# A change to a kernel

A Trainium2 kernel in raw Bass. Each change is traced through the code before it is run; then its result is given, and at the end why.

## The inputs

The reference program's inputs, by name, type and shape:

~~~text
x: float32 [8, 512, 256]
cond_1024: float32 [8, 256]
L0_cond_router_w: float32 [8, 256]
L0_cond_router_t_w: float32 [8, 256]
L0_cond_router_bias: float32 [8]
L0_cond_sw1: float32 [512, 256]
L0_cond_sw3: float32 [512, 256]
L0_cond_sw2: float32 [256, 512]
L0_cond_rw1: float32 [8, 128, 256]
L0_cond_rw2: float32 [8, 256, 128]
L1_cond_W1: float32 [256, 256]
L1_cond_b1: float32 [256]
L1_cond_W2: float32 [256, 256]
L1_cond_b2: float32 [256]
L2_cond_base_up: float32 [256, 256]
L2_cond_base_down: float32 [256, 256]
L2_cond_ln_gamma: float32 [256]
L2_cond_ln_beta: float32 [256]
L2_cond_W1: float32 [256, 256]
L2_cond_bias1: float32 [256]
L2_cond_W2: float32 [256, 8192]
L2_cond_bias2: float32 [8192]
L3_cond_Wxz: float32 [256, 256]
L3_cond_bxz: float32 [256]
L3_cond_Whz: float32 [256, 256]
L3_cond_bhz: float32 [256]
L3_cond_Wxr: float32 [256, 256]
L3_cond_bxr: float32 [256]
L3_cond_Whr: float32 [256, 256]
L3_cond_bhr: float32 [256]
L3_cond_Wxh: float32 [256, 256]
L3_cond_bxh: float32 [256]
L3_cond_Whh: float32 [256, 256]
L3_cond_bhh: float32 [256]
L3_cond_Whq: float32 [256, 256]
L3_cond_bhq: float32 [256]
~~~

## The kernel

This version passes the check below. Parts that the changes do not touch are left out, as marked.

~~~python
from contextlib import ExitStack
import numpy as np
import concourse.bass as bass
from concourse import mybir
ALU = mybir.AluOpType
ACT = mybir.ActivationFunctionType
F32 = mybir.dt.float32
BF16 = mybir.dt.bfloat16
F16 = mybir.dt.float16
U32 = mybir.dt.uint32
AX_X = mybir.AxisListType.X
AX_XY = mybir.AxisListType.XY
P = 128
B, T, D = 8, 512, 256
KC = D // P
TOK = P
STEPS = TOK // B
BLOCKS = T // STEPS
HS = 512
EXPERTS, HR = 8, 128
RANK = 8
BR = B * RANK
ADAPT = 4 * RANK * D
XPARTS = 3
HPARTS = 2
W_TOP, S_TOP = 14, 12
GATE_OPS = 13
Z, R, H = range(3)
EPS_GATE, EPS_LN = 1e-9, 1e-5
LEAST_PEAK = 2.0 ** -40
EXPONENT_BITS = 0x7F800000
def count(m, per, extra=0):
    return m[0] * (2 * per) + ((m[1] + 1) * per + extra)
# ... lines 34 to 39 left out
def build(nc, a, out):
    with ExitStack() as ctx:
        def sb(name, shape, dt=F32):
            return ctx.enter_context(nc.sbuf_tensor(name, shape, dt))
        def ps(name, shape=(P, 512), dt=F32):
            return ctx.enter_context(nc.psum_tensor(name, list(shape), dt))
        def sem(name):
            return ctx.enter_context(nc.semaphore(name))
# ... lines 48 to 56 left out
        l1w2 = sb("l1w2", [P, KC, D])
        l1b = sb("l1b", [P, 2, KC])
# ... lines 59 to 61 left out
        aw2 = sb("aw2", [P, KC, ADAPT])
        lnab = sb("lnab", [P, 3, KC])
        abias = sb("abias", [BR, 4, D])
        wx = sb("wx", [P, 3, KC, D])
        wh = sb("wh", [P, 3, KC, D])
        wrest = sb("wrest", [P, 3, KC, D])
# ... lines 68 to 79 stand in the diff
        condT = cond_tok[:, :, 0:B]
        cond = sb("cond", [B, D])
        tbias = sb("tbias", [P, EXPERTS])
        l1pre = sb("l1pre", [P, KC, B])
        l1sig = sb("l1sig", [P, KC, B])
        l1h = sb("l1h", [P, KC, B])
# ... lines 86 to 92 left out
        wrow = sb("wrow", [B, ADAPT])
        low = sb("low", [BR, 4, D])
        a2b1 = sb("a2b1", [P, 2, KC, BR])
# ... lines 96 to 115 left out
        pe_e = sb("pe_e", [P, 2, 4 * TOK])
        ge = sb("ge", [P, 2, 4 * TOK])
        x1 = sb("x1", [P, KC, TOK])
        x2 = sb("x2", [P, KC, TOK])
        g2 = sb("g2", [P, KC, TOK])
# ... lines 121 to 127 stand in the diff
        rhp = sb("rhp", [P, KC, HPARTS, B], F16)
        peak = sb("peak", [P, 4])
        peak4 = sb("peak4", [4, 1])
        peakd = sb("peakd", [4, 4])
        ones4 = sb("ones4", [4, P])
        power = sb("power", [P, 4])
        inv = sb("inv", [P, 4])
        wscale = sb("wscale", [P, 3])
        sscale = sb("sscale", [P, 1])
        xscale = sb("xscale", [P, 3])
# ... lines 138 to 141 left out
        rg = sb("rg", [P, KC, B])
        zg = sb("zg", [P, KC, B])
        zsum = sb("zsum", [P, KC, B])
        zh = sb("zh", [P, KC, B])
# ... lines 146 to 173 stand in the diff
        split_w, setup_pe, setup_act, setup_dve, wrow_dve, adapt_pe, lowT_pe, ready_dve = (
# ... lines 175 to 191 stand in the diff
                             "rh_low", "zsum_done", "zm_done", "fresh_done", "st_hi", "st_all", "st_low"))
        block = ctx.enter_context(nc.Block())
        def blocks(eng, body):
            body((0, 0), 0, False, True, True)
# ... lines 196 to 204 left out
        def _(sp):
# ... lines 206 to 216 left out
            for k in range(KC):
                sp.dma_start(aw2[:, k], a["aw2"][:, k], max_dma_last_dim=8192).then_inc(ad2_in, 16)
            sp.dma_start(down[:], a["down"]).then_inc(l2_in, 16)
            sp.dma_start(up[:], a["up"]).then_inc(l2_in, 16)
            for g in range(3):
                sp.dma_start(wx[:, g], a["wx"][g]).then_inc(wx_in, 16)
            sp.dma_start(wq[:], a["wq"]).then_inc(wq_in, 16)
            for i in range(4):
                sp.wait_ge(wrow_dve, 4 * (i + 1))
                for b in range(B):
                    src = wrow[b:b + 1, i * RANK * D:(i + 1) * RANK * D].rearrange("b (r d) -> b r d", r=RANK)
                    sp.dma_start(low[b * RANK:(b + 1) * RANK, i, :], src).then_inc(low_in, 16)
        @block.gpsimd
        def _(pool):
            pool.dma_start(xt[:, 0], a["xT"][:, :, 0:TOK]).then_inc(x_in[0], 16)
            pool.dma_start(ident[:], a["ident"]).then_inc(const_in, 16)
            pool.dma_start(iota[:], a["iota"]).then_inc(const_in, 16)
            pool.dma_start(own[:], a["own"]).then_inc(const_in, 16)
            pool.dma_start(rbias[:], a["rbias"].partition_broadcast(P)).then_inc(const_in, 16)
            pool.dma_start(xt[:, 1], a["xT"][:, :, TOK:2 * TOK]).then_inc(x_in[1], 16)
            for g in range(3):
                pool.dma_start(wh[:, g], a["wh"][g]).then_inc(rec_in, 16)
# ... lines 239 to 246 stand in the diff
            pool.wait_ge(setup_dve, 3)
            pool.tensor_tensor(lnv[:, 2:3], lnv[:, 0:1], lnv[:, 1:2], ALU.pow).then_inc(setup_pool, 1)
            def exp_scores(m):
                pool.wait_ge(score_in, count(m, 1))
                pool.tensor_tensor(expn[:], euler[:], score[:], ALU.pow).then_inc(score_exp, 1)
            pool.memset(euler[:], float(np.e)).then_inc(setup_pool, 1)
            pool.wait_ge(setup_pool, 2)
            exp_scores((0, 0))
            pool.wait_ge(scales_done, 1)
            for g in range(3):
                pool.tensor_scalar(wrest[:, g], wh[:, g], wscale[:, g:g + 1], None, ALU.mult).then_inc(split_w, 1)
# ... lines 258 to 263 stand in the diff
            def xcols(m):
                at = token_start(m)
                return at if type(at) is int else pool.snap(at)
            def load_x(at, par):
                pool.dma_start(xt[:, par], a["xT"][:, :, bass.ds(at, TOK)]).then_inc(x_in[par], 16)
            def store(m):
# ... lines 270 to 275 stand in the diff
            def body(m, par, has_y, has_l23, has_l0):
                if has_l0 and not (type(m[0]) is int and m[1] + 3 >= BLOCKS):
                    x_block = xcols(later(m, 3))
                    pool.wait_ge(x1_done, count(later(m, 1), 1))
# ... lines 280 to 288 left out
        def _(pe):
            def mm(o, w, x, start, stop):
                return pe.matmul(o, w, x, start=start, stop=stop, skip_group_check=True)
# ... lines 292 to 296 left out
            def up_chunks(ps_, w, par, chunks, done, last):
# ... lines 298 to 301 left out
                if last:
                    i.then_inc(done, 1)
            def spread_gates(m, ps_, experts, done, last):
                pe.wait_ge(gating, count(m, GATE_OPS))
                for e in experts:
                    i = mm(ps_[:, e % 4 * TOK:(e % 4 + 1) * TOK], comb[:, e:e + 1].to_broadcast([P, P]), ident[:],
                           True, True)
                if last:
                    i.then_inc(done, 1)
            def l0_out(half, kind, chunks, start=False, done=None):
# ... lines 312 to 315 left out
                if done is not None:
                    i.then_inc(done, 1)
            def mid_base(m):
                pe.wait_ge(x2_done, count(m, 1))
# ... lines 320 to 323 left out
            def low_in_rank(w, x, done):
                for k in range(KC):
                    i = mm(low_ps, a2b1[:, w, k], x[:, k], False, k == KC - 1)
                i.then_inc(done, 1)
            def mid_low(m):
                pe.wait_ge(um_done, count(m, 1))
                for half in range(KC):
                    i = mm(mid_ps[:, half], low[:, 3, half * P:(half + 1) * P], um[:], False, True)
                i.then_inc(mid_done, 1)
            def up_base(m):
                pe.wait_ge(g2_done, count(m, 1))
                for half in range(KC):
                    for k in range(KC):
                        mm(mid_ps[:, half], up[:, k, half * P:(half + 1) * P], g2[:, k], half == 0 and k == 0, False)
            def up_low(m):
                pe.wait_ge(vm_done, count(m, 1))
# ... lines 340 to 360 stand in the diff
                        i = mm(p_[:, half], whp[:, wpart, g, k, half * P:(half + 1) * P], view[:, k, part], False,
                               last is not None)
                if last is not None:
# ... lines 364 to 395 stand in the diff
                m1, m2 = later(m, 1), later(m, 2)
                if has_l0:
                    if s == 0:
                        scores(m2, par)
                    if s == 3:
                        up_chunks(A1, sw1, par, (2,), a1_done, False)
                    if s == 6:
                        up_chunks(A3, sw3, par, (3,), a3_done, True)
                    if s == 7:
                        up_chunks(E47, rw1, par, (4,), ex47_done, False)
                    if s == 8:
                        up_chunks(E47, rw1, par, (5,), ex47_done, False)
                    if s == 9:
                        pe.wait_ge(sa_done, count(m2, 1))
                        up_chunks(A1, rw1, par, (0,), ex03_done, False)
# ... lines 411 to 417 stand in the diff
                        l0_out(0, "s", (2, 3))
                    if s == 14:
                        l0_out(1, "s", (2, 3))
                    if s == 15:
                        pe.wait_ge(ge03_done, count(m2, 1))
# ... lines 423 to 432 left out
            def between_steps(m, par, s, has_y, has_l23, has_l0):
                m1, m2 = later(m, 1), later(m, 2)
                q = 1 - par
                if has_l23:
                    if s == 0:
                        mid_base(m1)
                    if s == 3:
# ... lines 440 to 454 stand in the diff
                    if s == 2:
                        up_chunks(A1, sw1, par, (0, 1), a1_done, False)
                    if s == 4:
                        up_chunks(A1, sw1, par, (3,), a1_done, True)
                        up_chunks(A3, sw3, par, (0,), a3_done, False)
                    if s == 5:
                        up_chunks(A3, sw3, par, (1, 2), a3_done, False)
                    if s == 8:
                        up_chunks(E47, rw1, par, (6, 7), ex47_done, True)
# ... lines 464 to 475 stand in the diff
                        pe.wait_ge(ge47_done, count(m2, 1))
                        l0_out(0, "r", (4, 5, 6, 7))
                    if s == 14:
                        l0_out(1, "r", (4, 5, 6, 7))
# ... lines 480 to 500 left out
            pe.wait_ge(ready_dve, 1)
            for k in range(KC):
                i = mm(E47[:, k * B:(k + 1) * B], cn[:, k * P:(k + 1) * P], ident[0:B, 0:B], True, True)
            i.then_inc(setup_pe, 1)
# ... lines 505 to 511 stand in the diff
            pe.wait_ge(ready_dve, 3)
            for half in range(KC):
                for k in range(KC):
                    i = mm(E5[:, half * B:(half + 1) * B], aw1[:, k, half * P:(half + 1) * P], cT[:, k],
                           k == 0, k == KC - 1)
            i.then_inc(setup_pe, 1)
            def l0_whole_a(m, par):
                scores(m, par)
# ... lines 520 to 530 stand in the diff
                l0_out(1, "s", (0, 1, 2, 3))
                pe.wait_ge(ge47_done, count(m, 1))
                l0_out(0, "r", (4, 5, 6, 7))
                l0_out(1, "r", (4, 5, 6, 7))
                pe.wait_ge(ge03_done, count(m, 1))
                l0_out(0, "r", (0, 1, 2, 3))
                l0_out(1, "r", (0, 1, 2, 3), done=l0_done)
# ... lines 538 to 553 stand in the diff
            l0_whole_b((0, 0), 0)
# ... lines 555 to 561 stand in the diff
            m0 = (0, 0)
            pe.wait_ge(l2_in, 32)
            mid_base(m0)
            low_in_rank(0, x2, u_done)
            l0_whole_a((0, 1), 1)
            mid_low(m0)
            up_base(m0)
# ... lines 569 to 583 stand in the diff
            y_out((0, BLOCKS - 1), 1)
        @block.scalar
        def _(act):
            def func(o, i, f, **kw):
                return act.activation(o, i, f, **kw)
            def tanh_a1(m):
                act.wait_ge(a1_done, count(m, 1))
                func(sig1[:], A1[:, :], ACT.Tanh, scale=0.5).then_inc(a1_sig, 1)
            def gelu_experts(m, group, p_, ready, done):
                act.wait_ge(ready, count(m, 1))
                func(pe_e[:, group], p_[:, :], ACT.Gelu).then_inc(done, 1)
# ... lines 595 to 618 stand in the diff
                    if s == 9:
                        gelu_experts(m2, 1, E47, ex47_done, pe47_done)
                    if s == 11:
                        gelu_experts(m2, 0, A1, ex03_done, pe03_done)
            tanh_scale = [act.alloc_register(f"tanh_scale{g}") for g in range(3)]
# ... lines 624 to 635 stand in the diff
            act.wait_ge(setup_pe, 5)
            for half in range(KC):
                i = func(ah[:, half], E5[:, half * B:(half + 1) * B], ACT.Gelu, bias=lnab[:, 2, half:half + 1])
            i.then_inc(setup_act, 1)
            act.wait_ge(setup_dve, 8)
            func(l1sig[:], l1pre[:], ACT.Tanh, scale=0.5).then_inc(setup_act, 1)
            m0, m1 = (0, 0), (0, 1)
            tanh_a1(m0)
            gelu_experts(m0, 1, E47, ex47_done, pe47_done)
            gelu_experts(m0, 0, A1, ex03_done, pe03_done)
# ... lines 646 to 656 stand in the diff
        @block.vector
        def _(dve):
            def add_router_bias(m):
                dve.wait_ge(scores_done, count(m, 1))
                dve.scalar_tensor_tensor(score[:], score_ps, -1.0, tbias[:], ALU.mult, ALU.subtract)\
                   .then_inc(score_in, 1)
            def gate_op(m, k):
                if k == 0:
                    dve.wait_ge(score_exp, count(m, 1))
                    i = dve.tensor_scalar(exp1[:], expn[:], 1.0, None, ALU.add)
                else:
                    dve.wait_ge(gating, count(m, GATE_OPS, k - GATE_OPS))
# ... lines 669 to 697 left out
                i.then_inc(gating, 1)
            def silu_a1(m):
                dve.wait_ge(a1_sig, count(m, 1))
                dve.scalar_tensor_tensor(sa[:], sig1[:], 1.0, A1[:, :], ALU.add, ALU.mult).then_inc(sa_done, 1)
            def times_a3(m):
                dve.wait_ge(a3_done, count(m, 1))
                dve.wait_ge(sa_done, count(m, 1))
                dve.tensor_tensor(gs[:], sa[:], A3[:, :], ALU.mult).then_inc(gs_done, 1)
            def times_gate(m, group, p_, ready, mine, done):
                dve.wait_ge(ready, count(m, 1))
                dve.wait_ge(mine, count(m, 1))
                dve.tensor_tensor(ge[:, group], pe_e[:, group], p_[:, :], ALU.mult).then_inc(done, 1)
            def finish_l0(m, par):
                dve.wait_ge(l0_done, count(m, 1))
                dve.scalar_tensor_tensor(x1[:], l0_ps, 1.0 / 6.0, xt[:, par], ALU.mult, ALU.add).then_inc(x1_done, 1)
            def l1(m):
                dve.wait_ge(x1_done, count(m, 1))
                g = gate2[:].unsqueeze(2).to_broadcast([P, KC, STEPS, B])
                dve.tensor_tensor(x2[:].rearrange("p k (t b) -> p k t b", b=B),
                                  x1[:].rearrange("p k (t b) -> p k t b", b=B), g, ALU.mult).then_inc(x2_done, 1)
            def keep_own(m, dst, ready, done):
                dve.wait_ge(ready, count(m, 1))
                dve.tensor_tensor(dst[:], own[:], low_ps, ALU.mult).then_inc(done, 1)
# ... lines 721 to 734 stand in the diff
                    dve.wait_ge(stored, count(m, 16, -16))
                for half in range(KC):
                    i = dve.scalar_tensor_tensor(osb[:, half], y_ps[:, half], bq[:, half:half + 1], x3[:, par, half],
                                                 ALU.add, ALU.add)
                i.then_inc(out_done, 1)
            def early(m, par, s, has_y, has_l23, has_l0):
                m1, m2 = later(m, 1), later(m, 2)
                q = 1 - par
                if has_l23:
                    if s == 0:
                        finish_l0(m1, q)
                    if s == 2:
                        keep_own(m1, um, u_done, um_done)
                    if s == 5:
# ... lines 749 to 758 stand in the diff
                    if s == 1:
                        add_router_bias(m2)
                    if s == 4:
                        gate_op(m2, 0)
                    if s == 6:
                        silu_a1(m2)
                    if s == 5:
                        gate_op(m2, 2)
                    if s == 7:
                        gate_op(m2, 6)
                    if s == 8:
                        times_a3(m2)
# ... lines 771 to 777 stand in the diff
                m1, m2 = later(m, 1), later(m, 2)
                q = 1 - par
# ... lines 780 to 789 stand in the diff
                            gate_op(m2, k)
            def body(m, par, has_y, has_l23, has_l0):
                for s in range(STEPS):
                    n = step_count(m, s)
                    bp, bs = before(par, s)
                    old = hist[:, bp, :, bs * B:(bs + 1) * B]
                    new = hist[:, par, :, s * B:(s + 1) * B]
                    early(m, par, s, has_y, has_l23, has_l0)
# ... lines 798 to 805 stand in the diff
                    dve.wait_ge(zg_done, n)
                    dve.tensor_scalar(zm[:], zg[:], -1.0, sscale[:], ALU.add, ALU.mult).then_inc(zm_done, 1)
                    dve.wait_ge(zm_done, n)
                    dve.scalar_tensor_tensor(zh[:], zg[:], 1.0, old, ALU.add, ALU.mult)
                    dve.wait_ge(ht_done, n)
                    dve.tensor_tensor(fresh[:], zm[:], ht[:], ALU.mult).then_inc(fresh_done, 1)
# ... lines 812 to 814 left out
                    dve.scalar_tensor_tensor(new, zh[:], 0.5, fresh[:], ALU.mult, ALU.subtract).then_inc(st_all, 1)
                    dve.wait_ge(st_all, n + 1)
                    dve.tensor_tensor(state[:, :, 1], new, state[:, :, 0], ALU.subtract).then_inc(st_low, 1)
            c_ = [0]
            def link(i):
                c_[0] += 1
                i.then_inc(setup_dve, 1)
                dve.wait_ge(setup_dve, c_[0])
# ... lines 823 to 827 left out
            dve.wait_ge(setup_pool, 1)
            dve.tensor_scalar(cn[:], cond[:], meanvar[:, 0:1], lnv[:, 2:3], ALU.subtract, ALU.mult).then_inc(ready_dve, 1)
# ... lines 830 to 837 left out
            dve.scalar_tensor_tensor(l1h[:], l1sig[:], 1.0, l1pre[:], ALU.add, ALU.mult).then_inc(ready_dve, 1)
            dve.wait_ge(setup_pe, 3)
            dve.wait_ge(ad_in, 32)
            for k in range(KC):
                i = dve.tensor_scalar(cT[:, k], E47[:, k * B:(k + 1) * B], lnab[:, 0, k:k + 1], lnab[:, 1, k:k + 1],
                                      ALU.mult, ALU.add)
# ... lines 844 to 856 stand in the diff
                for g in range(3):
                    dve.tensor_reduce(peak[:, g:g + 1], wh[:, g], AX_XY, ALU.max, apply_absolute_value=True)\
                       .then_inc(peaks_dve, 1)
                dve.tensor_reduce(peak[:, 3:4], condT, AX_XY, ALU.max, apply_absolute_value=True).then_inc(peaks_dve, 1)
# ... lines 861 to 871 stand in the diff
                dve.wait_ge(peaks_dve, 9)
                dve.reciprocal(inv[:], power[:]).then_inc(peaks_dve, 1)
                dve.wait_ge(peaks_dve, 10)
                dve.tensor_scalar(wscale[:], inv[:, 0:3], 2.0 ** W_TOP, None, ALU.mult)
                dve.tensor_scalar(sscale[:], inv[:, 3:4], 2.0 ** S_TOP, None, ALU.mult)
                dve.tensor_scalar(qscale[:], power[:, 3:4], 0.5 * 2.0 ** -S_TOP, None, ALU.mult)
                for g, times, half in ((Z, 2.0, 0.5), (R, 2.0, 0.5), (H, 4.0, 1.0)):
                    top = 2.0 ** (W_TOP + S_TOP) * times
                    dve.tensor_scalar(xscale[:, g:g + 1], inv[:, g:g + 1], inv[:, 3:4], top, ALU.mult, ALU.mult)
                    i = dve.tensor_scalar(unscale[:, g:g + 1], power[:, g:g + 1], power[:, 3:4], half / top,
                                          ALU.mult, ALU.mult)
# ... lines 883 to 890 stand in the diff
            def l0_whole_a(m):
                add_router_bias(m)
                gates_whole(m)
# ... lines 894 to 900 stand in the diff
            l0_whole_a(m0)
# ... lines 902 to 908 stand in the diff
            dve.tensor_scalar(state[:, :, 0], condT, sscale2[:], None, ALU.mult).then_inc(st_hi, 1)
            dve.tensor_scalar(last, condT, sscale2[:], None, ALU.mult).then_inc(st_all, 1)
            dve.wait_ge(st_all, 1)
            dve.tensor_tensor(state[:, :, 1], last, state[:, :, 0], ALU.subtract).then_inc(st_low, 1)
            l0_whole_b(m0)
            finish_l0(m0, 0)
            l1(m0)
            dve.wait_ge(low_in, 4 * B * 16)
# ... lines 917 to 932 stand in the diff
def kernel(**inputs):
    import concourse.bacc as _bacc
    from concourse.bass_utils import run_bass_kernel_spmd as _run
    f = {k: np.asarray(v) for k, v in inputs.items()}
    def rows(w):
        return np.ascontiguousarray(w.reshape(-1, P, w.shape[-1]).transpose(1, 0, 2))
    def vec(v):
        return v.reshape(KC, P).T
    g3 = ("z", "r", "h")
    L0, L1, L2, L3 = ("L0_cond_", "L1_cond_", "L2_cond_", "L3_cond_")
    w2 = f[L2 + "W2"].reshape(D, 4, D, RANK).transpose(0, 1, 3, 2).reshape(D, ADAPT)
    tok = np.arange(TOK)
    arrays = {
# ... lines 946 to 953 left out
        "l1b": np.stack([vec(f[L1 + "b1"]), vec(f[L1 + "b2"])], 1),
        "down": rows(f[L2 + "base_down"]), "up": rows(f[L2 + "base_up"].T),
        "aw1": rows(f[L2 + "W1"]), "aw2": rows(w2),
        "lnab": np.stack([vec(f[L2 + n]) for n in ("ln_gamma", "ln_beta", "bias1")], 1),
        "abias": f[L2 + "bias2"].reshape(4, D, RANK).transpose(2, 0, 1),
# ... lines 959 to 966 stand in the diff
        "own": (np.arange(BR)[:, None] // RANK == tok[None] % B).astype(np.float32),
    }
    nc = _bacc.Bacc("TRN2", target_bir_lowering=False, num_devices=1)
# ... lines 970 to 979 left out
~~~

## The check

Each version is built for the chip and then run in the instruction-level simulator with its race detector on. The run must end, and the outputs must be finite and agree with the reference within bounds. A version can fail by a data race, a semaphore race, a deadlock, NaN or inf, wrong values, a read of memory that it has not written, or a refusal by the build. The simulator fills memory that was never written with NaN and refuses most reads of bytes that still belong to an earlier tile.

## Change 1, to the kernel above

~~~diff
--- before.py
+++ after.py
@@ -68,12 +68,10 @@
         whp = sb("whp", [P, HPARTS, 3, KC, D], F16)
         wq = sb("wq", [P, KC, D])
         wqh = sb("wqh", [P, KC, D])
-        bx = sb("bx", [P, 3, KC])
-        bh = sb("bh", [P, 3, KC])
-        bxh = sb("bxh", [P, 3, KC])
+        brow = sb("brow", [XPARTS, 3, D], BF16)
+        ones_row = sb("ones_row", [XPARTS, TOK], BF16)
         bq = sb("bq", [P, KC])
         ident = sb("ident", [P, P])
-        identb = sb("identb", [P, P], BF16)
         iota = sb("iota", [P, EXPERTS])
         own = sb("own", [BR, TOK])
         cond_tok = sb("cond_tok", [P, KC, TOK])
@@ -121,7 +119,10 @@
         um = sb("um", [BR, TOK])
         vm = sb("vm", [BR, TOK])
         x3 = sb("x3", [P, 2, KC, TOK])
-        xp = aw2[:, 0, 0:2 * XPARTS * 3 * KC * TOK].rearrange("p (u a g k t) -> p u a g k t", u=2, a=XPARTS, g=3, k=KC)
+        bx = whp[0:XPARTS, 1].rearrange("p g k d -> p (g k d)").bitcast(F32).rearrange("p (g d) -> p g d", g=3)
+        bh = low[0:XPARTS, 0:3]
+        bpart = ge[0:XPARTS].rearrange("p u c -> p (u c)").bitcast(BF16)[:, 0:2 * 3 * D]\
+            .rearrange("p (u g d) -> p u g d", u=2, g=3)
         hist = aw2[:, 1, 0:2 * KC * TOK].rearrange("p (u k t) -> p u k t", u=2, k=KC)
         state = sb("state", [P, KC, HPARTS, B], F16)
         rh = sb("rh", [P, KC, B])
@@ -146,28 +147,24 @@
         ht = sb("ht", [P, KC, B])
         fresh = sb("fresh", [P, KC, B])
         osb = sb("osb", [P, KC, TOK])
-        xpv = xp.bitcast(BF16)
-        def xp_part(par, part, g, s):
-            return xpv[:, par, part, g, :, 2 * s * B + 1:2 * (s + 1) * B:2]
         def before(par, s):
             return (par, s - 1) if s else (1 - par, STEPS - 1)
-        p_r, p_z, p_h = ps("p_r"), ps("p_z"), ps("p_h")
-        bank = [ps(f"bank{i}") for i in range(5)]
-        A1, A3, E47, D4, E5 = bank
-        pr = p_r[:, 0:KC * B].rearrange("p (k c) -> p k c", k=KC)
-        ph = p_h[:, 0:KC * B].rearrange("p (k c) -> p k c", k=KC)
-        pz = p_z[:, 0:KC * XPARTS * B].rearrange("p (k a c) -> p k a c", k=KC, a=XPARTS)
-        y_ps = D4[:, 0:KC * TOK].rearrange("p (k t) -> p k t", k=KC)
-        score_ps = D4[:, KC * TOK:KC * TOK + EXPERTS]
+        gate_rh = [ps(f"gate_rh{i}") for i in range(2)]
+        gate_z = [ps(f"gate_z{i}") for i in range(2)]
+        rh_ps = [t[:, :].rearrange("p (g k t) -> p g k t", g=2, k=KC) for t in gate_rh]
+        z_ps = [t[:, :].rearrange("p (a k t) -> p a k t", a=HPARTS, k=KC) for t in gate_z]
+        A1, A3, E47, E5 = (ps(f"bank{i}") for i in range(4))
+        spare = (gate_rh[0], gate_z[0], gate_rh[1])
+        y_ps = E47[:, 0:KC * TOK].rearrange("p (k t) -> p k t", k=KC)
+        score_ps = E47[:, KC * TOK:KC * TOK + EXPERTS]
         l0_ps = E5[:, 0:KC * TOK].rearrange("p (k t) -> p k t", k=KC)
         mid_ps = E5[:, 0:KC * TOK].rearrange("p (k t) -> p k t", k=KC)
         low_ps = E5[0:BR, KC * TOK:(KC + 1) * TOK]
-        proj_ps = E5[:, :].rearrange("p (g k t) -> p g k t", g=2, k=KC)
         cond_in, l1_in, ad_in, ad2_in, l0_in, l0r_in, l2_in, rec_in, const_in, wx_in = (
             sem(n) for n in ("cond_in", "l1_in", "ad_in", "ad2_in", "l0_in", "l0r_in", "l2_in", "rec_in",
                              "const_in", "wx_in"))
-        abias_in, bias_in, wq_in, setup_pool, peaks_dve, peaks_pe, scales_done = (
-            sem(n) for n in ("abias_in", "bias_in", "wq_in", "setup_pool", "peaks_dve", "peaks_pe", "scales_done"))
+        abias_in, bias_in, wq_in, wx_scaled, setup_pool, peaks_dve, peaks_pe, scales_done = (
+            sem(n) for n in ("abias_in", "bias_in", "wq_in", "wx_scaled", "setup_pool", "peaks_dve", "peaks_pe", "scales_done"))
         x_in = [sem("x_in0"), sem("x_in1")]
         stored = sem("stored")
         low_in = sem("low_in")
@@ -175,17 +172,13 @@
             sem(n) for n in ("split_w", "setup_pe", "setup_act", "setup_dve", "wrow_dve", "adapt_pe", "lowT_pe",
                              "ready_dve"))
         names = ("scores_done", "a1_done", "a3_done", "ex47_done", "ex03_done", "cb47_done", "cb03_done", "l0_done",
-                 "u_done", "mid_done", "v_done", "l2_done", "projrz_done", "projh_done", "y_done",
-                 "score_exp", "a1_sig", "xprz_done", "xph_done",
-                 "score_in", "gating", "sa_done", "gs_done", "pe47_done", "ge47_done", "pe03_done", "ge03_done",
-                 "x1_done", "x2_done", "um_done", "g2_done", "vm_done", "x3_done", "rz_mid", "rz_low", "h_mid_x",
-                 "h_low_x", "out_done")
+                 "u_done", "mid_done", "v_done", "l2_done", "y_done",
+                 "score_exp", "a1_sig", "score_in", "gating", "sa_done", "gs_done", "pe47_done", "ge47_done", "pe03_done", "ge03_done",
+                 "x1_done", "x2_done", "um_done", "g2_done", "vm_done", "x3_done", "out_done")
         (scores_done, a1_done, a3_done, ex47_done, ex03_done, cb47_done, cb03_done, l0_done,
-         u_done, mid_done, v_done, l2_done, projrz_done, projh_done, y_done,
-         score_exp, a1_sig, xprz_done, xph_done,
-         score_in, gating, sa_done, gs_done, pe47_done, ge47_done, pe03_done, ge03_done,
-         x1_done, x2_done, um_done, g2_done, vm_done, x3_done, rz_mid, rz_low, h_mid_x,
-         h_low_x, out_done) = (sem(n) for n in names)
+         u_done, mid_done, v_done, l2_done, y_done,
+         score_exp, a1_sig, score_in, gating, sa_done, gs_done, pe47_done, ge47_done, pe03_done, ge03_done,
+         x1_done, x2_done, um_done, g2_done, vm_done, x3_done, out_done) = (sem(n) for n in names)
         (r_done, z_done, h_done, rg_done, zg_done, ht_done, rh_hi, rh_all, rh_low, zsum_done, zm_done,
          fresh_done, st_hi, st_all, st_low) = (
             sem(n) for n in ("r_done", "z_done", "h_done", "rg_done", "zg_done", "ht_done", "rh_hi", "rh_all",
@@ -239,8 +232,8 @@
             pool.dma_start(l1w1[:], a["l1w1"]).then_inc(l1_in, 16)
             pool.dma_start(l1w2[:], a["l1w2"]).then_inc(l1_in, 16)
             pool.dma_start(l1b[:], a["l1b"]).then_inc(l1_in, 16)
-            pool.dma_start(bx[:], a["bx"]).then_inc(bias_in, 16)
-            pool.dma_start(bh[:], a["bh"]).then_inc(bias_in, 16)
+            pool.dma_start(bx, a["bx"].partition_broadcast(XPARTS)).then_inc(bias_in, 16)
+            pool.dma_start(bh, a["bh"].partition_broadcast(XPARTS)).then_inc(bias_in, 16)
             pool.dma_start(bq[:], a["bq"]).then_inc(bias_in, 16)
             for b in range(B):
                 pool.dma_start(abias[b * RANK:(b + 1) * RANK], a["abias"]).then_inc(abias_in, 16)
@@ -258,6 +251,7 @@
             pool.wait_ge(split_w, 3)
             pool.tensor_copy(whp[:, 0], wrest[:]).then_inc(split_w, 1)
             pool.wait_ge(split_w, 4)
+            pool.wait_ge(scales_done, 1 + 3 * XPARTS)
             pool.tensor_tensor(whp[:, 1], wrest[:], whp[:, 0], ALU.subtract).then_inc(split_w, 1)
             pool.wait_ge(wq_in, 16)
             pool.tensor_scalar(wqh[:], wq[:], qscale[:], None, ALU.mult).then_inc(split_w, 1)
@@ -270,6 +264,9 @@
                 at = xcols(m)
                 pool.wait_ge(out_done, count(m, 1))
                 pool.dma_start(out[:, :, bass.ds(at, TOK)], osb[:]).then_inc(stored, 16)
+            pool.wait_ge(wx_in, 16 * 3)
+            for g in range(3):
+                pool.tensor_scalar(wx[:, g], wx[:, g], xscale[:, g:g + 1], None, ALU.mult).then_inc(wx_scaled, 1)
             pool.wait_ge(x1_done, 1)
             load_x(2 * TOK, 0)
             exp_scores((0, 1))
@@ -340,21 +337,17 @@
                 for half in range(KC):
                     i = mm(mid_ps[:, half], low[:, 0, half * P:(half + 1) * P], vm[:], False, True)
                 i.then_inc(l2_done, 1)
-            def project(par, slot, g, half, done=None):
+            def project(par, g, half):
+                o = z_ps[par][:, 0, half] if g == Z else rh_ps[par][:, g - 1, half]
+                mm(o, brow[:, g, half * P:(half + 1) * P], ones_row[:], g != H and half == 0, False)
                 for k in range(KC):
-                    i = mm(proj_ps[:, slot, half], wx[:, g, k, half * P:(half + 1) * P], x3[:, par, k],
-                           k == 0, k == KC - 1)
-                if done is not None:
-                    i.then_inc(done, 1)
+                    mm(o, wx[:, g, k, half * P:(half + 1) * P], x3[:, par, k], False, False)
             def y_out(m, par):
                 pe.wait_ge(st_all, step_count(m, STEPS - 1) + 1)
                 for half in range(KC):
                     for k in range(KC):
                         i = mm(y_ps[:, half], wqh[:, k, half * P:(half + 1) * P], hist[:, par, k], k == 0, k == KC - 1)
                 i.then_inc(y_done, 1)
-            def inject(p_, par, g, s, start=True):
-                for part in range(XPARTS):
-                    mm(p_, identb[:], xp_part(par, part, g, s), start and part == 0, False)
             def recur(p_, g, wpart, view, part, last=None):
                 for half in range(KC):
                     for k in range(KC):
@@ -364,32 +357,25 @@
                     i.then_inc(last, 1)
             def step(m, par, s):
                 n = step_count(m, s)
-                if s == 0:
-                    pe.wait_ge(h_low_x, count(m, 1))
-                    pe.wait_ge(rz_low, count(m, 1))
-                    inject(pr, par, R, s)
+                now = slice(s * B, (s + 1) * B)
+                pr = rh_ps[par][:, 0, :, now]
                 pe.wait_ge(st_hi, n)
                 recur(pr, R, 0, state, 0)
                 recur(pr, R, 1, state, 0)
-                inject(ph, par, H, s)
                 pe.wait_ge(st_low, n)
                 recur(pr, R, 0, state, 1, r_done)
-                mm(pz.rearrange("p k a c -> p a k c"), identb[:],
-                   xpv[:, par, :, Z, :, 2 * s * B + 1:2 * (s + 1) * B:2], True, False)
                 for wpart in range(HPARTS):
                     for half in range(KC):
                         for k in range(KC):
-                            i = mm(pz[:, half, 0:HPARTS].rearrange("p a c -> p (a c)"),
-                                   whp[:, wpart, Z, k, half * P:(half + 1) * P],
-                                   state[:, k].rearrange("p a c -> p (a c)"), False, wpart == HPARTS - 1)
+                            i = mm(z_ps[par][:, :, half, now], whp[:, wpart, Z, k, half * P:(half + 1) * P],
+                                   state[:, k], False, wpart == HPARTS - 1)
                 i.then_inc(z_done, 1)
             def step_end(m, par, s):
                 n = step_count(m, s)
+                ph = rh_ps[par][:, 1, :, s * B:(s + 1) * B]
                 pe.wait_ge(rh_hi, n)
                 recur(ph, H, 0, rhp, 0)
                 recur(ph, H, 1, rhp, 0)
-                if s + 1 < STEPS:
-                    inject(pr, par, R, s + 1)
                 pe.wait_ge(rh_low, n)
                 recur(ph, H, 0, rhp, 1, h_done)
             def between_z_h(m, par, s, has_y, has_l23, has_l0):
@@ -411,7 +397,7 @@
                     if s == 10:
                         up_chunks(A1, rw1, par, (1,), ex03_done, False)
                     if s == 11:
-                        spread_gates(m2, D4, (4, 5), cb47_done, False)
+                        spread_gates(m2, E47, (4, 5), cb47_done, False)
                     if s == 12:
                         spread_gates(m2, A3, (2, 3), cb03_done, True)
                     if s == 13:
@@ -440,15 +426,14 @@
                         up_base(m1)
                     if s == 6:
                         pe.wait_ge(x3_done, count(m1, 1))
-                        project(q, 0, R, 0)
-                        project(q, 0, R, 1)
+                        project(q, R, 0)
+                        project(q, R, 1)
                     if s == 7:
-                        project(q, 1, Z, 0)
-                        project(q, 1, Z, 1, projrz_done)
+                        project(q, Z, 0)
+                        project(q, Z, 1)
                     if s == 9:
-                        pe.wait_ge(xprz_done, count(m1, 1))
-                        project(q, 0, H, 0)
-                        project(q, 0, H, 1, projh_done)
+                        project(q, H, 0)
+                        project(q, H, 1)
                 if has_y and s == 1:
                     y_out(later(m, -1), q)
                 if has_l0:
@@ -464,12 +449,10 @@
                     if s == 10:
                         up_chunks(A1, rw1, par, (2, 3), ex03_done, True)
                     if s == 11:
-                        spread_gates(m2, D4, (6, 7), cb47_done, True)
+                        spread_gates(m2, E47, (6, 7), cb47_done, True)
                         pe.wait_ge(gs_done, count(m2, 1))
                         spread_gates(m2, A3, (0, 1), cb03_done, False)
                     if s == 12:
-                        if has_l23:
-                            pe.wait_ge(xph_done, count(m1, 1))
                         l0_out(0, "s", (0, 1), start=True)
                         l0_out(1, "s", (0, 1))
                     if s == 13:
@@ -505,7 +488,7 @@
             pe.wait_ge(ready_dve, 2)
             for half in range(KC):
                 for k in range(KC):
-                    i = mm(D4[:, half * B:(half + 1) * B], l1w2[:, k, half * P:(half + 1) * P], l1h[:, k],
+                    i = mm(gate_rh[1][:, half * B:(half + 1) * B], l1w2[:, k, half * P:(half + 1) * P], l1h[:, k],
                            k == 0, k == KC - 1)
             i.then_inc(setup_pe, 1)
             pe.wait_ge(ad_in, 32)
@@ -520,11 +503,13 @@
                 up_chunks(A1, sw1, par, range(4), a1_done, True)
                 up_chunks(A3, sw3, par, range(4), a3_done, True)
                 pe.wait_ge(l0r_in, 48)
+                pe.wait_ge(score_in, count(m, 1))
                 up_chunks(E47, rw1, par, range(4, 8), ex47_done, True)
                 pe.wait_ge(sa_done, count(m, 1))
                 up_chunks(A1, rw1, par, range(0, 4), ex03_done, True)
             def l0_whole_b(m, par):
-                spread_gates(m, D4, (4, 5, 6, 7), cb47_done, True)
+                pe.wait_ge(pe47_done, count(m, 1))
+                spread_gates(m, E47, (4, 5, 6, 7), cb47_done, True)
                 pe.wait_ge(gs_done, count(m, 1))
                 spread_gates(m, A3, (0, 1, 2, 3), cb03_done, True)
                 l0_out(0, "s", (0, 1, 2, 3), start=True)
@@ -538,16 +523,16 @@
             pe.wait_ge(setup_dve, 10)
             l0_whole_a((0, 0), 0)
             pe.wait_ge(peaks_dve, 5)
-            mm(p_r[0:4, 0:P], peak[:], ident[:], True, True).then_inc(peaks_pe, 1)
+            mm(gate_rh[0][0:4, 0:P], peak[:], ident[:], True, True).then_inc(peaks_pe, 1)
             pe.wait_ge(peaks_dve, 7)
-            mm(p_z[:, 0:4], ones4[:], peakd[:], True, True).then_inc(peaks_pe, 1)
+            mm(gate_z[0][:, 0:4], ones4[:], peakd[:], True, True).then_inc(peaks_pe, 1)
             pe.wait_ge(scales_done, 1)
             pe.wait_ge(ad2_in, 32)
             pe.wait_ge(setup_act, 2)
             for c in range(ADAPT // 512):
                 if c >= 3:
                     pe.wait_ge(wrow_dve, c - 2)
-                p_ = (p_r, p_z, p_h)[c % 3]
+                p_ = spare[c % 3]
                 for k in range(KC):
                     i = mm(p_[0:B, :], ah[:, k], aw2[:, k, c * 512:(c + 1) * 512], k == 0, k == KC - 1)
                 i.then_inc(adapt_pe, 1)
@@ -555,7 +540,7 @@
             pe.wait_ge(ready_dve, 4)
             for i_, src in enumerate((2, 1)):
                 for k in range(KC):
-                    i = mm(p_r[:, (i_ * KC + k) * BR:(i_ * KC + k + 1) * BR], low[:, src, k * P:(k + 1) * P],
+                    i = mm(gate_rh[0][:, (i_ * KC + k) * BR:(i_ * KC + k + 1) * BR], low[:, src, k * P:(k + 1) * P],
                            ident[0:BR, 0:BR], True, True)
             i.then_inc(lowT_pe, 1)
             pe.wait_ge(ready_dve, 5)
@@ -569,15 +554,11 @@
             low_in_rank(1, g2, v_done)
             up_low(m0)
             pe.wait_ge(x3_done, 1)
-            pe.wait_ge(wx_in, 16 * 3)
-            project(0, 0, R, 0)
-            project(0, 0, R, 1)
-            project(0, 1, Z, 0)
-            project(0, 1, Z, 1, projrz_done)
-            pe.wait_ge(xprz_done, 1)
-            project(0, 0, H, 0)
-            project(0, 0, H, 1, projh_done)
-            pe.wait_ge(xph_done, 1)
+            pe.wait_ge(wx_scaled, 3)
+            pe.wait_ge(scales_done, 1 + 3 * XPARTS)
+            for g in (R, Z, H):
+                for half in range(KC):
+                    project(0, g, half)
             l0_whole_b((0, 1), 1)
             pe.wait_ge(split_w, 6)
             blocks(pe, body)
@@ -595,24 +576,12 @@
             def gelu_mid(m):
                 act.wait_ge(mid_done, count(m, 1))
                 func(g2[:], mid_ps, ACT.Gelu).then_inc(g2_done, 1)
-            def evacuate(m, par, slot, g, ready, done=None):
-                act.wait_ge(ready, count(m, 1))
-                for half in range(KC):
-                    i = func(xp[:, par, 0, g, half], proj_ps[:, slot, half], ACT.Identity, bias=bxh[:, g, half:half + 1],
-                             scale=xscale[:, g:g + 1])
-                if done is not None:
-                    i.then_inc(done, 1)
             def after(m, par, s, has_y, has_l23, has_l0):
                 m1, m2 = later(m, 1), later(m, 2)
                 q = 1 - par
                 if has_l23:
                     if s == 2:
                         gelu_mid(m1)
-                    if s == 8:
-                        evacuate(m1, q, 0, R, projrz_done)
-                        evacuate(m1, q, 1, Z, projrz_done, xprz_done)
-                    if s == 10:
-                        evacuate(m1, q, 0, H, projh_done, xph_done)
                 if has_l0:
                     if s == 5:
                         tanh_a1(m2)
@@ -624,12 +593,13 @@
             def body(m, par, has_y, has_l23, has_l0):
                 for s in range(STEPS):
                     n = step_count(m, s)
+                    now = slice(s * B, (s + 1) * B)
                     act.wait_ge(r_done, n)
-                    func(rg[:], pr, ACT.Tanh, scale=tanh_scale[R]).then_inc(rg_done, 1)
+                    func(rg[:], rh_ps[par][:, 0, :, now], ACT.Tanh, scale=tanh_scale[R]).then_inc(rg_done, 1)
                     act.wait_ge(zsum_done, n)
                     func(zg[:], zsum[:], ACT.Tanh, scale=tanh_scale[Z]).then_inc(zg_done, 1)
                     act.wait_ge(h_done, n)
-                    func(ht[:], ph, ACT.Tanh, scale=tanh_scale[H]).then_inc(ht_done, 1)
+                    func(ht[:], rh_ps[par][:, 1, :, now], ACT.Tanh, scale=tanh_scale[H]).then_inc(ht_done, 1)
                     after(m, par, s, has_y, has_l23, has_l0)
             act.wait_ge(setup_dve, 6)
             func(l1sig[:], l1pre[:], ACT.Tanh, scale=0.5).then_inc(setup_act, 1)
@@ -646,11 +616,8 @@
             tanh_a1(m1)
             gelu_mid(m0)
             gelu_experts(m1, 1, E47, ex47_done, pe47_done)
+            gelu_experts(m1, 0, A1, ex03_done, pe03_done)
             act.wait_ge(scales_done, 1)
-            evacuate(m0, 0, 0, R, projrz_done)
-            evacuate(m0, 0, 1, Z, projrz_done, xprz_done)
-            evacuate(m0, 0, 0, H, projh_done, xph_done)
-            gelu_experts(m1, 0, A1, ex03_done, pe03_done)
             for g in (Z, R, H):
                 act.reg_load(tanh_scale[g], unscale[0:1, g:g + 1].bitcast(U32))
             blocks(act, body)
@@ -721,14 +688,6 @@
             def finish_l2(m, par):
                 dve.wait_ge(l2_done, count(m, 1))
                 dve.scalar_tensor_tensor(x3[:, par], x2[:], 2.0, mid_ps, ALU.mult, ALU.add).then_inc(x3_done, 1)
-            def split(par, part, gates, waits, done):
-                for q, v in waits:
-                    dve.wait_ge(q, v)
-                a_, b_ = gates
-                hi = xpv[:, par, part - 1, a_:b_].rearrange("p g k (t two) -> p (g k) t two", two=2)[:, :, :, 1]
-                src = xp[:, par, part - 1, a_:b_].rearrange("p g k t -> p (g k) t")
-                dst = xp[:, par, part, a_:b_].rearrange("p g k t -> p (g k) t")
-                dve.tensor_tensor(dst, src, hi, ALU.subtract).then_inc(done, 1)
             def y_add(m, par):
                 dve.wait_ge(y_done, count(m, 1))
                 if not (type(m[0]) is int and m[1] == 0):
@@ -749,10 +708,6 @@
                         keep_own(m1, vm, v_done, vm_done)
                     if s == 6:
                         finish_l2(m1, q)
-                    if s == 9:
-                        split(q, 1, (Z, H), [(xprz_done, count(m1, 1))], rz_mid)
-                    if s == 11:
-                        split(q, 2, (Z, H), [(rz_mid, count(m1, 1))], rz_low)
                 if has_y and s == 2:
                     y_add(later(m, -1), q)
                 if has_l0:
@@ -771,7 +726,7 @@
                     if s == 10:
                         gate_op(m2, 11)
                     if s == 12:
-                        times_gate(m2, 1, D4, cb47_done, pe47_done, ge47_done)
+                        times_gate(m2, 1, E47, cb47_done, pe47_done, ge47_done)
                     if s == 14:
                         times_gate(m2, 0, A3, cb03_done, pe03_done, ge03_done)
             def late(m, par, s, has_y, has_l23, has_l0):
@@ -780,10 +735,6 @@
                 if has_l23:
                     if s == 0:
                         l1(m1)
-                    if s == 13:
-                        split(q, 1, (H, H + 1), [(xph_done, count(m1, 1))], h_mid_x)
-                    if s == 14:
-                        split(q, 2, (H, H + 1), [(h_mid_x, count(m1, 1))], h_low_x)
                 if has_l0:
                     for at, k in ((4, 1), (5, 3), (6, 4), (6, 5), (7, 7), (8, 8), (9, 9), (9, 10), (10, 12)):
                         if s == at:
@@ -798,8 +749,9 @@
                     dve.wait_ge(rg_done, n)
                     dve.scalar_tensor_tensor(rhp[:, :, 0], rg[:], 1.0, old, ALU.add, ALU.mult).then_inc(rh_hi, 1)
                     dve.scalar_tensor_tensor(rh[:], rg[:], 1.0, old, ALU.add, ALU.mult).then_inc(rh_all, 1)
+                    z_now = z_ps[par][:, :, :, s * B:(s + 1) * B]
                     dve.wait_ge(z_done, n)
-                    dve.tensor_reduce(zsum[:], pz.rearrange("p k a c -> p k c a"), AX_X, ALU.add).then_inc(zsum_done, 1)
+                    dve.tensor_reduce(zsum[:], z_now.rearrange("p a k c -> p k c a"), AX_X, ALU.add).then_inc(zsum_done, 1)
                     dve.wait_ge(rh_all, n)
                     dve.tensor_tensor(rhp[:, :, 1], rh[:], rhp[:, :, 0], ALU.subtract).then_inc(rh_low, 1)
                     late(m, par, s, has_y, has_l23, has_l0)
@@ -844,13 +796,13 @@
             i.then_inc(ready_dve, 1)
             dve.wait_ge(setup_pe, 4)
             for half in range(KC):
-                link(dve.tensor_scalar(l1pre[:, half], D4[:, half * B:(half + 1) * B], 0.5, l1b[:, 1, half:half + 1],
+                link(dve.tensor_scalar(l1pre[:, half], gate_rh[1][:, half * B:(half + 1) * B], 0.5, l1b[:, 1, half:half + 1],
                                        ALU.mult, ALU.add))
             dve.wait_ge(setup_act, 3)
             link(dve.tensor_scalar(gate2[:], l1sig[:], 0.5, 2.5, ALU.mult, ALU.add))
             dve.wait_ge(bias_in, 16 * 3)
-            dve.tensor_copy(identb[:], ident[:])
-            link(dve.tensor_tensor(bxh[:], bx[:], bh[:], ALU.add))
+            dve.memset(ones_row[:], 1.0)
+            link(dve.tensor_tensor(bx, bx, bh, ALU.add))
             def find_scales():
                 dve.memset(ones4[:], 1.0)
                 dve.wait_ge(rec_in, 48)
@@ -861,11 +813,11 @@
                 dve.wait_ge(peaks_dve, 4)
                 dve.tensor_scalar(peak[:, 3:4], peak[:, 3:4], 1.0, None, ALU.max).then_inc(peaks_dve, 1)
                 dve.wait_ge(peaks_pe, 1)
-                dve.tensor_reduce(peak4[:], p_r[0:4, 0:P], AX_X, ALU.max).then_inc(peaks_dve, 1)
+                dve.tensor_reduce(peak4[:], gate_rh[0][0:4, 0:P], AX_X, ALU.max).then_inc(peaks_dve, 1)
                 dve.wait_ge(peaks_dve, 6)
                 dve.tensor_scalar(peakd[:], ident[0:4, 0:4], peak4[:], None, ALU.mult).then_inc(peaks_dve, 1)
                 dve.wait_ge(peaks_pe, 2)
-                dve.tensor_scalar(inv[:], p_z[:, 0:4], LEAST_PEAK, None, ALU.max).then_inc(peaks_dve, 1)
+                dve.tensor_scalar(inv[:], gate_z[0][:, 0:4], LEAST_PEAK, None, ALU.max).then_inc(peaks_dve, 1)
                 dve.wait_ge(peaks_dve, 8)
                 dve.tensor_scalar(power[:].bitcast(U32), inv[:].bitcast(U32), EXPONENT_BITS, None, ALU.bitwise_and)\
                    .then_inc(peaks_dve, 1)
@@ -883,8 +835,20 @@
                 i.then_inc(peaks_dve, 1)
                 dve.wait_ge(peaks_dve, 11)
                 for g in range(3):
-                    i = dve.tensor_scalar(bxh[:, g], bxh[:, g], xscale[:, g:g + 1], None, ALU.mult)
+                    i = dve.tensor_scalar(bx[:, g], bx[:, g], xscale[0:XPARTS, g:g + 1], None, ALU.mult)
                 i.then_inc(scales_done, 1)
+                rows = ident[0:XPARTS]
+                for part in range(XPARTS):
+                    dve.wait_ge(scales_done, 1 + 3 * part)
+                    dve.tensor_copy(bpart[:, part % 2], bx).then_inc(scales_done, 1)
+                    dve.wait_ge(scales_done, 2 + 3 * part)
+                    dve.tensor_tensor(bx, bx, bpart[:, part % 2], ALU.subtract).then_inc(scales_done, 1)
+                    if part == 0:
+                        i = dve.tensor_scalar(brow[:], bpart[:, 0], rows[:, 0:1], None, ALU.mult)
+                    else:
+                        i = dve.scalar_tensor_tensor(brow[:], bpart[:, part % 2], rows[:, part:part + 1], brow[:],
+                                                     ALU.mult, ALU.add)
+                    i.then_inc(scales_done, 1)
             def gates_whole(m):
                 for k in range(GATE_OPS):
                     gate_op(m, k)
@@ -894,7 +858,7 @@
                 silu_a1(m)
                 times_a3(m)
             def l0_whole_b(m):
-                times_gate(m, 1, D4, cb47_done, pe47_done, ge47_done)
+                times_gate(m, 1, E47, cb47_done, pe47_done, ge47_done)
                 times_gate(m, 0, A3, cb03_done, pe03_done, ge03_done)
             m0, m1 = (0, 0), (0, 1)
             dve.wait_ge(const_in, 64)
@@ -902,7 +866,7 @@
             find_scales()
             for c in range(ADAPT // 512):
                 dve.wait_ge(adapt_pe, c + 1)
-                dve.tensor_copy(wrow[:, c * 512:(c + 1) * 512], (p_r, p_z, p_h)[c % 3][0:B, :]).then_inc(wrow_dve, 1)
+                dve.tensor_copy(wrow[:, c * 512:(c + 1) * 512], spare[c % 3][0:B, :]).then_inc(wrow_dve, 1)
             dve.tensor_scalar(sscale2[:], sscale[:], 2.0, None, ALU.mult).then_inc(peaks_dve, 1)
             dve.wait_ge(peaks_dve, 12)
             last = hist[:, 1, :, (STEPS - 1) * B:STEPS * B]
@@ -917,16 +881,12 @@
             dve.wait_ge(abias_in, 16 * B)
             dve.tensor_tensor(low[:], low[:], abias[:], ALU.add).then_inc(ready_dve, 1)
             dve.wait_ge(lowT_pe, 1)
-            dve.tensor_copy(a2b1[:], p_r[:, 0:2 * KC * BR].rearrange("p (i k c) -> p i k c", i=2, k=KC))\
+            dve.tensor_copy(a2b1[:], gate_rh[0][:, 0:2 * KC * BR].rearrange("p (i k c) -> p i k c", i=2, k=KC))\
                .then_inc(ready_dve, 1)
             keep_own(m0, um, u_done, um_done)
             l0_whole_a(m1)
             keep_own(m0, vm, v_done, vm_done)
             finish_l2(m0, 0)
-            split(0, 1, (Z, H), [(xprz_done, 1)], rz_mid)
-            split(0, 2, (Z, H), [(rz_mid, 1)], rz_low)
-            split(0, 1, (H, H + 1), [(xph_done, 1)], h_mid_x)
-            split(0, 2, (H, H + 1), [(h_mid_x, 1)], h_low_x)
             l0_whole_b(m1)
             blocks(dve, body)
             y_add((0, BLOCKS - 1), 1)
@@ -959,8 +919,8 @@
         "wx": np.stack([rows(f[L3 + "Wx" + g].T) for g in g3]),
         "wh": np.stack([rows(f[L3 + "Wh" + g].T) for g in g3]),
         "wq": rows(f[L3 + "Whq"].T),
-        "bx": np.stack([vec(f[L3 + "bx" + g]) for g in g3], 1),
-        "bh": np.stack([vec(f[L3 + "bh" + g]) for g in g3], 1),
+        "bx": np.stack([f[L3 + "bx" + g] for g in g3]),
+        "bh": np.stack([f[L3 + "bh" + g] for g in g3]),
         "bq": vec(f[L3 + "bhq"]),
         "ident": np.eye(P, dtype=np.float32),
         "iota": np.tile(np.arange(EXPERTS, dtype=np.float32), (P, 1)),
~~~

### Trace

1. Hunks in order.
 - SBUF names: `bx`, `bh`, `bxh`, `identb` go; `brow` [3,3,256] bf16 and `ones_row` [3,128] bf16 come.
 - Aliases: `bx` over `whp[0:3,1]`, `bh` over `low[0:3,0:3]`, `bpart` over `ge[0:3]`; `xp` goes.
 - PSUM: `gate_rh` x2, `gate_z` x2, A1, A3, E47, E5; `y_ps` and `score_ps` move from D4 to E47; `proj_ps` goes.
 - Semaphores: `wx_scaled` added; the proj, xprz, xph, rz and h split semaphores removed.
 - Pool: broadcast loads of `bx`, `bh`; a wait before `whp[:, 1]`; scaling of `wx` in place.
 - PE: `project` writes gate banks; `inject` goes; `step` and `step_end` use columns `now`; setup banks renamed; two waits added around E47.
 - ACT: `evacuate` goes, and the gelu of A1 for m1 moves up.
 - DVE: `split` goes, `zsum` reduces two parts, `find_scales` makes three bias parts.
 - Host: `bx`, `bh` become [3,256].

2. Banks and shapes. 2+2+4 = 8 tiles of 2 KiB per partition, the whole PSUM. `rh_ps` is 2·2·128 = 512 columns and `z_ps` the same. `bx`: 3·2·256 = 1536 F16 elements are 768 F32 = 3·256. `bpart`: 2·512 F32 are 2048 BF16, and 1536 are used. SBUF gains 1536+256 bytes and loses 72+256; the total cannot be formed from the printed lines.

3. Do the accumulation flags work without a start per step? `project` for R passes `g != H and half == 0`, so only R half 0 starts in `gate_rh`. By the Trainium skill's PSUM page this clears the bits of the whole bank on the quadrants written, and M is 128, so on all four. R half 1 and later both H halves find clear bits and overwrite with the bias row; the two `wx` matmuls then add. The order in the loop is R at s 6, Z at 7, H at 9, and R, Z, H in setup, so no start follows H's write. Z half 0 starts in `gate_z` and clears part a=1 too.

4. Part a=1 of Z is never projected. At step 0, half 0, the first matmul writes `z_ps[par][:, :, half, now]`, [128,2,8], with start False: a=0 has set bits and adds, a=1 has clear bits and overwrites. The next three matmuls (k=1, then wpart 1 with k=0,1) add. Half 1 has its own columns; steps 7 and 15 use columns 56:64 and 120:128, untouched in a=1 until then. Both parts are written before `tensor_reduce`, which yields projection plus both state parts. No NaN enters from `gate_z[1]`, although nothing earlier writes that bank.

5. Same-bank accesses within a step. ACT reads `rh_ps[par][:, 0]` after `r_done`; PE next writes that bank in `step_end` after `rh_hi`, which follows `rg_done`. ACT reads the H columns after `h_done`; the next R matmul waits `st_hi`, which follows `fresh` and `ht_done`. DVE reads `gate_z[par]` after `z_done`; the next Z write comes after the next `st_hi`, behind zsum, zg, zm. Projections at s 6 to 9 go to bank q, whose last readers belong to the previous block's step 15, before this block's first `st_hi`.

6. E47 now carries scores, y, experts 4..7 and gates 4..7. In a middle block:
 - scores(m2) at s 0. Its old reader, `times_gate` at DVE s 12 of the block before, precedes `st_hi`.
 - `add_router_bias` stands in DVE `early` at s 1, ahead of `rh_hi` of s 1. PE's `y_out` at s 1 stands in `between_steps`; the call order in PE's body is left out, but that name and `step_end`'s wait on `rh_hi` put it behind.
 - `y_add` at DVE s 2, `up_chunks(E47` at PE s 7: five steps of state waits lie between.
 - gelu of E47 is ACT's `after` at s 9, following `ex47_done` from s 8. PE overwrites at s 11 after `st_hi` of step 11, which needs `ht` of step 10; ACT issues that after the gelu and its queue is strict FIFO by the Trainium skill.
 - `times_gate(m2, 1, E47` at s 12 waits `cb47_done`, raised at s 11.
 None overlaps.

7. E47 in setup. `cT` is read from E47 before DVE's links 7 to 10, and PE waits `setup_dve` 10 before `l0_whole_a`. There `score_in` precedes `up_chunks(E47`, and `pe47_done` precedes `spread_gates`. scores for (0,1) follow `low_in_rank(0, x2`, hence `x2_done`, hence m0's `times_gate`. scores for (0,2) follow `ge47_done` of (0,1).

8. Can the added waits deadlock? Pool waits `scales_done` 10 and `wx_in` 48 before `exp_scores((0, 1))`. `find_scales` needs PE only for two peak matmuls, which follow `l0_whole_a((0, 0), 0)`, and Pool's `exp_scores((0, 0))` is ahead of these waits. ACT: `gelu_mid(m0)` waits `mid_done`, which PE gives after `l0_whole_a((0, 1), 1)`; that one waits `score_in`, `sa_done`, from DVE and ACT's `tanh_a1(m1)`, both earlier. The moved gelu of A1 waits `ex03_done` of the same call. No cycle.

9. `scales_done` counts: first 1, then part 0: copy 2, subtract 3, brow 4; part 1 waits 4, ends 7; part 2 waits 7, ends 10 = 1 + 3·3. The subtract waits 2+3·part, so the copy is complete. All increments are DVE's, and the brow operation of each part is waited for before the next part's copy.

10. Alias lifetimes. `bx`: does Pool's write of `whp[:, 1]` trample it? `scales_done` 10 comes first. `bh`: its only reader is link 10; SP writes `low` after `wrow_dve` 4, later on DVE. `bpart`: `ge` is first written by `times_gate(m0` on DVE after `find_scales`, after waits on adapt, cb47 and others. DVE waits `bias_in` 48, all three loads, before reading.

11. `brow`: column `part` of `ident[0:3]` selects row `part`, so K=3 against ones sums the three bf16 remainders: the scaled bias to about 24 bits. All three partitions hold finite copies, so no zero times NaN. `ones_row` is set before link 10, which PE waited for; `brow` is behind PE's `scales_done` 10.

12. `wx` scaling: Pool operates on SBUF only, and `xscale` was finished before `scales_done` 1. PE waits `wx_scaled` 3. The factor is the one `evacuate` applied, and `unscale` is unaltered, so magnitudes agree.

13. Removed waits. `xph_done` before `l0_out` at s 12 guarded `proj_ps` in E5; E5's last reader is now `finish_l2`, and PE waits `x3_done` at s 6, and in setup. Spare banks: `l1pre` reads `gate_rh[1]` before `scales_done` 1, ahead of adapt chunk 2; `a2b1` reads `gate_rh[0]` before `ready_dve` 5; `gate_z[0]`'s wrow copies precede `ready_dve` 4. Each comes before `project(0, ...)`.

14. Weighing: no fault was found. The riskiest new access is the Z matmul over half-cleared columns, closed by the bank-wide clear of `project(q, Z, 0)`; next is E47's reuse at s 11, closed by the ACT order. What remains is the unprintable SBUF total and the left-out lines. The forecast is a pass.

Verdict before the run: it passes the check (chance of passing: 82 in 100).

### Result

The version passed the check.

## Why change 1 passed

A near version failed with a data race:

~~~text
PsumBankConflict: PSUM bank conflict (core 0): PE WRITE(bank2) and the earlier Activation READ(bank2) both use PSUM bank 6, partitions 0-31, and nothing orders them: the earlier instruction is Activation instruction #6 and engine PE is only synchronized with Activation instructions through #5.
Prior Instruction I-4583 : ACT Activation wait:S[ex47_done]>=1 out=[dt.float32@pe_e_set+512:[[1024, 128], [1, 512]]] in=[dt.float32@bank2_set:[[512, 128], [1, 512]], 0, 1, 0] func=ActivationFunctionType.Gelu  update:S[pe47_done]++1
[cut]
~~~

From that version to this one:

~~~diff
--- before.py
+++ after.py
@@ -509,4 +509,5 @@
                 up_chunks(A1, rw1, par, range(0, 4), ex03_done, True)
             def l0_whole_b(m, par):
+                pe.wait_ge(pe47_done, count(m, 1))
                 spread_gates(m, E47, (4, 5, 6, 7), cb47_done, True)
                 pe.wait_ge(gs_done, count(m, 1))
~~~

Gates 4 to 7 used to be spread into `D4`, which also held `y_ps` and `score_ps` but was a different bank from `E47`. Now `spread_gates(m, E47, (4, 5, 6, 7), cb47_done, True)` overwrites the bank from which ACT's `gelu_experts(m0, 1, E47, ex47_done, pe47_done)` reads experts 4 to 7. `E47` is `bank2`, the seventh PSUM tile declared, hence PSUM bank 6.

The waits inside `spread_gates` and `l0_whole_a` do not cover that read. `gating` runs through Pool and DVE. `sa_done` follows `a1_sig`, ACT's fifth printed instruction, and the gelu of `E47` is the sixth. The near version's message says just this: PE is synchronized with ACT "through #5", and the unordered reader is "Activation instruction #6", which updates `pe47_done`. The added `pe.wait_ge(pe47_done, count(m, 1))` is the missing edge.

The steady blocks have no such wait at s 11. There the gelu at s 9 precedes ACT's tanh of step 10, on which the state that PE awaits at step 11 depends.

The deciding rule comes from the message and agrees with the Trainium skill's PSUM page: two engines on one bank and 32-partition quadrant must be ordered, and hardware does not arbitrate but raises an error. The near version on a chip: not run.

The trace in hindsight. The forecast was right. Step 7 decided it: "`pe47_done` precedes `spread_gates`" is the line that the near version lacks. Step 6 closed the steady blocks by the ACT order and the state chain. Step 14 ranked the Z matmul over half-cleared columns and the reuse at s 11 as the riskiest places and left out the setup reuse, where the near version broke. Step 6 partly rested on the left-out body of PE for the order of `y_out` against `step_end`. Step 7's link numbers start in left-out lines, though ACT's `act.wait_ge(setup_dve, 8)` agrees with them. The result settles that the SBUF total that step 2 could not form fits, and, for the simulator, that left-out order.

To carry over. When a change moves a matmul's output into a PSUM bank that another engine still reads, check separately in setup and in the steady loop that the writer waits on that reader's own completion or on something that follows it; a wait on an earlier instruction of the same engine does not cover a later one.
